# A change to a kernel

A Trainium2 kernel in raw Bass for eight cores. Each change is traced through the code before it is run; then its result is given, and at the end why.

## The inputs

The reference program's inputs, by name, type and shape, before any split over the cores:

~~~text
r_num_features: float32 [2048, 13]
r_cat_features: int32 [2048, 26]
L0_rec_W_num: float32 [13, 64]
L0_rec_b_num: float32 [13, 64]
L0_rec_cat_tables: float32 [26, 1250, 64]
L0_rec_W_Q: float32 [3, 64, 64]
L0_rec_W_K: float32 [3, 64, 64]
L0_rec_W_V: float32 [3, 64, 64]
L0_rec_W_O: float32 [3, 64, 64]
L0_rec_W_Res: float32 [3, 64, 64]
L0_rec_W_final: float32 [1, 2496]
L0_rec_b_final: float32 [1]
~~~

## The kernel

This version passes the check below.

~~~python
from contextlib import ExitStack
import concourse.bass as bass
from concourse import mybir
F32 = mybir.dt.float32
I32 = mybir.dt.int32
U32 = mybir.dt.uint32
ALU = mybir.AluOpType
ACT = mybir.ActivationFunctionType
AX = mybir.AxisListType.X
B, NUM_NUM, NUM_CAT, VOCAB = 2048, 13, 26, 1250
E, L, H = 64, 3, 2
F = NUM_NUM + NUM_CAT
D = E // H
SCALE = float(D) ** -0.5
P = 128
CORES = 8
PER_CORE = B // CORES
J = 3
T = 2
G = 2
TOK = J * F
HALF = P // G
QROWS = HALF + F
GROUP = T * J
GROUPS = -(-PER_CORE // GROUP)
CHUNKS = -(-GROUPS // G)
NT = G * T
COLS = CHUNKS * NT
CAT_ROWS = J * NUM_CAT
NUM_ROWS = J * NUM_NUM
MAIN_GROUP = 2 * CAT_ROWS // 3
REST_GROUP = CAT_ROWS - MAIN_GROUP
WIDE = G * MAIN_GROUP
RESTS = 2 * G
assert RESTS * REST_GROUP == WIDE and CHUNKS % 2 == 0
PAIRS = CHUNKS // 2
PARTS, ROWS = 1, GROUPS * J
ZROWS = CHUNKS * J
AHEAD, PAST = 3, 4
STEPS = range(-AHEAD, CHUNKS + PAST)
def groups_in(c):
    return min(G, GROUPS - c * G)
def rows_in(c):
    return HALF * (groups_in(c) - 1) + F
def recsys_attention(nc, num, cat, tables, w_key, w_val, wres_t, w_fin, b_fin, out):
    with ExitStack() as ctx:
        def sb(name, shape, dt=F32):
            return ctx.enter_context(nc.sbuf_tensor(name, shape, dt))
        def bank(name):
            return ctx.enter_context(nc.psum_tensor(name, [P, 512], F32))
        def sem(name):
            return ctx.enter_context(nc.semaphore(name))
        def each_layer(name, layers=L):
            return [sem(f"{name}{n}") for n in range(layers)]
        key_in = sb("key_in", [E, L, T + 1, E])
        wk_sb, wq_sb = key_in[:, :, 0:T, :], key_in[:, :, T, :]
        val_in = sb("val_in", [E, L, T + 1, E])
        wv_sb, wo_sb = val_in[:, :, 0:T, :], val_in[:, :, T, :]
        key_w = sb("key_w", [P, L, H, E])
        val_w = sb("val_w", [P, L - 1, H, E])
        res_w = sb("res_w", [P, L - 1, E])
        fin_in = sb("fin_in", [E, F + T * E])
        fin_w, wres_sb = fin_in[:, 0:F], fin_in[:, F:]
        mixed_w = sb("mixed_w", [E, H, T, E])
        out_w = sb("out_w", [P, H, F])
        skip_w = sb("skip_w", [P, F])
        fin_b = sb("fin_b", [ZROWS, 1])
        ident = sb("ident", [P, P])
        same = sb("same", [P, J])
        halves = sb("halves", [P, T])
        pairs = sb("pairs", [QROWS, G])
        cat_sb = sb("cat_sb", [CAT_ROWS, COLS + 1], I32)
        cat_all = sb("cat_all", [CAT_ROWS, COLS + 1])
        cat_f, base_f = cat_all[:, 0:COLS], cat_all[:, COLS:]
        neg_f = sb("neg_f", [CAT_ROWS, COLS])
        row_f = sb("row_f", [CAT_ROWS, COLS])
        main_f, main_neg = [sb(name, [WIDE, CHUNKS * T]) for name in ("main_f", "main_neg")]
        main_base = sb("main_base", [WIDE, 1])
        row_main = sb("row_main", [WIDE, CHUNKS, T], U32)
        row_rest = sb("row_rest", [WIDE, PAIRS, T], U32)
        slide = sb("slide", [CAT_ROWS, 2 * MAIN_GROUP + WIDE])
        slide_rest = sb("slide_rest", [CAT_ROWS, 2 * MAIN_GROUP + WIDE])
        num_in = sb("num_in", [G * NUM_ROWS, CHUNKS * T + 2 * E])
        num_sb, num_w, num_b = num_in[:, 0:CHUNKS * T], num_in[:, CHUNKS * T:CHUNKS * T + E], num_in[:, CHUNKS * T + E:]
        tok_main = sb("tok_main", [WIDE, CHUNKS, T, E])
        tok_rest = sb("tok_rest", [WIDE, PAIRS, T, E])
        tok_num = sb("tok_num", [G * NUM_ROWS, 2, T, E])
        tok_mul = sb("tok_mul", [G * NUM_ROWS, T, E])
        x = [sb(f"x{n}", [P, 2, G, TOK]) for n in range(L)]
        keys = [sb(f"keys{n}", [P, G, J, H, F]) for n in range(L)]
        vals = [sb(f"vals{n}", [TOK, T, G, H, E]) for n in range(L - 1)]
        probs = [[sb(f"probs{n}", [QROWS, T, H, J, F])] for n in range(L - 1)]
        probs.append([sb(f"probs{L - 1}_{k}", [QROWS, T, H, J, F]) for k in range(2)])
        top = [sb(f"top{n}", [QROWS, T, H, J]) for n in range(L)]
        den = [sb(f"den{n}", [QROWS, T, H, J]) for n in range(L)]
        inv = [sb(f"inv{n}", [QROWS, T, H, J]) for n in range(L)]
        mix = [sb(f"mix{n}", [TOK, T * H, J, G, F]) for n in range(L - 1)]
        worth = sb("worth", [QROWS, T, H, J, F])
        gain = sb("gain", [QROWS, T, H, J, F])
        skip = sb("skip", [P, G, J, F])
        num_h = sb("num_h", [QROWS, T, H, J])
        part_h = sb("part_h", [QROWS, T, H, J])
        partial = sb("partial", [QROWS, T, CHUNKS, J])
        partial_skip = sb("partial_skip", [P, G, CHUNKS, J])
        z, size, ez, y = [sb(name, [ZROWS, G, T]) for name in ("z", "size", "ez", "y")]
        ps_key, ps_x = bank("ps_key"), bank("ps_x")
        ps_ty = ctx.enter_context(nc.psum_tensor("ps_ty", [P, G, 512], F32))
        ps_y = ps_ty[:, 1, :]
        ps_s = ctx.enter_context(nc.psum_tensor("ps_s", [P, T, 512], F32))
        ps_val = ctx.enter_context(nc.psum_tensor("ps_val", [P, T, 512], F32))
        kq_loaded = sem("kq_loaded")
        vo_loaded = sem("vo_loaded")
        res_loaded = sem("res_loaded")
        num_loaded = sem("num_loaded")
        fin_loaded = sem("fin_loaded")
        cat_loaded = sem("cat_loaded")
        blank = sem("blank")
        masks_made = sem("masks_made")
        key_prod = sem("key_prod")
        val_prod = sem("val_prod")
        out_prod = sem("out_prod")
        mixed_kept = sem("mixed_kept")
        key_kept = sem("key_kept")
        val_kept = sem("val_kept")
        out_kept = sem("out_kept")
        idx_step = sem("idx_step")
        slides_made = sem("slides_made")
        main_placed = sem("main_placed")
        rest_placed = sem("rest_placed")
        main_step = sem("main_step")
        rest_idx = sem("rest_idx")
        zeroed = sem("zeroed")
        mul_done = sem("mul_done")
        num_ready = sem("num_ready")
        main_in = [sem(f"main_in{k}") for k in range(4)]
        rest_in = [sem(f"rest_in{k}") for k in range(2)]
        x_turned = sem("x_turned")
        x_ready = each_layer("x_ready")
        key_done = each_layer("key_done")
        key_ready = each_layer("key_ready")
        val_done = each_layer("val_done")
        val_ready = each_layer("val_ready")
        s_done = each_layer("s_done")
        top_ready = each_layer("top_ready")
        sub_ready = each_layer("sub_ready")
        exp_ready = each_layer("exp_ready")
        den_ready = each_layer("den_ready")
        inv_ready = each_layer("inv_ready")
        p_ready = each_layer("p_ready", L - 1)
        r_done = each_layer("r_done", L - 1)
        t_done = each_layer("t_done", L - 1)
        mix_ready = each_layer("mix_ready", L - 1)
        y_done = each_layer("y_done", L - 1)
        gain_ready = sem("gain_ready")
        skip_ready = sem("skip_ready")
        skip_summed = sem("skip_summed")
        num_done = sem("num_done")
        part_done = sem("part_done")
        fin_done = sem("fin_done")
        z_done = sem("z_done")
        e_done = sem("e_done")
        y_step = sem("y_step")
        written = sem("written")
        tab_rows = tables.rearrange("c v e -> (c v) e")
        TURNED = G * TOK + G * TOK % 2
        TILES = ((0, HALF), (HALF, TOK))
        last_l = L - 1
        MAIN_IDX_MADE = 4
        def chunks_at(i):
            return [i - lag if 0 <= i - lag < CHUNKS else None for lag in range(-AHEAD, PAST + 1)]
        def tokens_of(n, c):
            return x[n][:, c % 2, 0:groups_in(c)].rearrange("p g x -> p (g x)")
        def probs_of(n, c):
            return probs[n][c % len(probs[n])]
        def token_cols(c):
            return slice(c % 2 * G * TOK, (c % 2 + 1) * G * TOK)
        with nc.Block() as block:
            @block.sync
            def _(sp):
                sp.dma_start(cat_sb[:], cat).then_inc(cat_loaded, 16)
                sp.dma_start(val_in[:], w_val).then_inc(vo_loaded, 16)
                sp.dma_start(fin_in[:], w_fin).then_inc(fin_loaded, 16)
                for t in range(T):
                    sp.dma_start(res_w[E * t:E * (t + 1)], wres_t.rearrange("l i o -> i l o")).then_inc(res_loaded, 16)
                sp.wait_ge(y_step, 6)
                for g in range(G):
                    n = CHUNKS - (g >= groups_in(CHUNKS - 1))
                    sp.dma_start(out[0:GROUPS * J].rearrange("(s j) t -> s j t", j=J)[g:g + G * (n - 1) + 1:G],
                                 y[0:n * J, g, :]).then_inc(written, 16)
                sp.wait_ge(written, 16 * G)
            @block.gpsimd
            def _(pool):
                def gather_main(c, t):
                    if c >= 4:
                        pool.wait_ge(x_turned, c - 3)
                    pool.indirect_dma_start(
                        out=tok_main[:, c, t, :], out_offset=None, in_=tab_rows,
                        in_offset=bass.IndirectOffsetOnAxis(ap=row_main[:, c, t:t + 1], axis=0),
                    ).then_inc(main_in[c % 4], 16)
                def gather_rest(m, t):
                    if m >= 2:
                        pool.wait_ge(x_turned, 2 * m - 3)
                    pool.indirect_dma_start(
                        out=tok_rest[:, m, t, :], out_offset=None, in_=tab_rows,
                        in_offset=bass.IndirectOffsetOnAxis(ap=row_rest[:, m, t:t + 1], axis=0),
                    ).then_inc(rest_in[m % 2], 16)
                def gather_next(i, k):
                    m, odd = (i + 3) // 2, (i + 3) % 2
                    if 1 <= m < PAIRS:
                        if odd == 0:
                            if k < 2:
                                gather_main(2 * m, k)
                            else:
                                gather_rest(m, 0)
                        elif k == 0:
                            gather_rest(m, 1)
                        else:
                            gather_main(2 * m + 1, k - 1)
                def multiply_numbers(c):
                    if c:
                        pool.wait_ge(num_ready, c)
                    nc.gpsimd.tensor_tensor(
                        tok_mul[:], num_w.unsqueeze(1).to_broadcast([G * NUM_ROWS, T, E]),
                        num_sb[:, c * T:(c + 1) * T].unsqueeze(2).to_broadcast([G * NUM_ROWS, T, E]),
                        ALU.mult).then_inc(mul_done, 1)
                def add_bias(c):
                    pool.wait_ge(mul_done, c + 1)
                    if c >= 2:
                        pool.wait_ge(x_turned, c - 1)
                    nc.gpsimd.tensor_tensor(tok_num[:, c % 2], tok_mul[:],
                                            num_b.unsqueeze(1).to_broadcast([G * NUM_ROWS, T, E]), ALU.add).then_inc(num_ready, 1)
                def multiply_skip(c):
                    pool.wait_ge(x_ready[last_l], c + 1)
                    if c:
                        pool.wait_ge(skip_summed, c)
                    ng = groups_in(c)
                    nc.gpsimd.tensor_tensor(skip[:, 0:ng].rearrange("p g j f -> p (g j) f"),
                                            x[last_l][:, c % 2, 0:ng].rearrange("p g (j f) -> p (g j) f", j=J),
                                            skip_w[:].unsqueeze(1).to_broadcast([P, ng * J, F]), ALU.mult).then_inc(skip_ready, 1)
                def multiply_worth(c):
                    pool.wait_ge(val_ready[last_l], c + 1)
                    pool.wait_ge(exp_ready[last_l], c + 1)
                    if c:
                        pool.wait_ge(num_done, c)
                    rows = rows_in(c)
                    nc.gpsimd.tensor_tensor(gain[0:rows].rearrange("p t h j k -> p (t h j k)"),
                                            probs_of(last_l, c)[0:rows].rearrange("p t h j k -> p (t h j k)"),
                                            worth[0:rows].rearrange("p t h j k -> p (t h j k)"), ALU.mult).then_inc(gain_ready, 1)
                nc.gpsimd.memset(slide[:], 0.0).then_inc(slides_made, 1)
                pool.wait_ge(slides_made, 1)
                nc.gpsimd.affine_select(out=slide[:], in_=slide[:], compare_op=ALU.not_equal, fill=1.0, base=-MAIN_GROUP,
                                        pattern=[[1, 2 * MAIN_GROUP + WIDE]], channel_multiplier=-1).then_inc(slides_made, 1)
                pool.wait_ge(slides_made, 2)
                nc.gpsimd.affine_select(out=slide_rest[:], in_=slide[:], compare_op=ALU.is_ge, fill=0.0, base=-MAIN_GROUP,
                                        pattern=[[0, 2 * MAIN_GROUP + WIDE]], channel_multiplier=1).then_inc(slides_made, 1)
                nc.gpsimd.memset(ident[:], 0.0)
                nc.gpsimd.memset(same[:], 1.0).then_inc(blank, 1)
                pool.wait_ge(blank, 1)
                nc.gpsimd.affine_select(out=ident[:], in_=ident[:], compare_op=ALU.not_equal, fill=1.0, base=0,
                                        pattern=[[-1, P]], channel_multiplier=1)
                nc.gpsimd.affine_select(out=same[:], in_=same[:], compare_op=ALU.is_ge, fill=0.0, base=0,
                                        pattern=[[-F, J]], channel_multiplier=1).then_inc(blank, 1)
                pool.wait_ge(blank, 2)
                nc.gpsimd.affine_select(out=same[:], in_=same[:], compare_op=ALU.is_ge, fill=0.0, base=F - 1,
                                        pattern=[[F, J]], channel_multiplier=-1).then_inc(masks_made, 1)
                pool.wait_ge(main_step, MAIN_IDX_MADE)
                for t in range(T):
                    gather_main(0, t)
                pool.wait_ge(rest_idx, 1)
                for t in range(T):
                    gather_rest(0, t)
                pool.wait_ge(num_loaded, 16)
                multiply_numbers(0)
                add_bias(0)
                for t in range(T):
                    gather_main(1, t)
                for i in STEPS:
                    ahead3, ahead2, ahead1, this, past1, past2, past3, past4 = chunks_at(i)
                    gather_next(i, 0)
                    if ahead2:
                        multiply_numbers(ahead2)
                        add_bias(ahead2)
                    if past2 is not None:
                        multiply_skip(past2)
                    gather_next(i, 1)
                    if past3 is not None:
                        multiply_worth(past3)
                    gather_next(i, 2)
                for k in range(4):
                    pool.wait_ge(main_in[k], 16 * T * len(range(k, CHUNKS, 4)))
                for k in range(2):
                    pool.wait_ge(rest_in[k], 16 * T * len(range(k, PAIRS, 2)))
            @block.tensor
            def _(pe):
                def turn(c):
                    ng, m = groups_in(c), c // 2
                    x = ps_x[:, token_cols(c)].rearrange("p (g x) -> p g x", g=G)
                    pe.wait_ge(main_in[c % 4], 16 * T * (c // 4 + 1))
                    if c % 2 == 0:
                        pe.wait_ge(rest_in[m % 2], 16 * T * (m // 2 + 1))
                    pe.wait_ge(num_ready, c + 1)
                    if c:
                        pe.wait_ge(x_ready[0], c)
                    nc.tensor.transpose(x[:, :, 0:MAIN_GROUP], tok_main[:, c].rearrange("p t e -> p (t e)"), ident[0:WIDE, 0:WIDE])
                    if c % 2 == 0:
                        nc.tensor.transpose(ps_x[:, 0:RESTS * TOK].rearrange("p (n x) -> p n x", n=RESTS)[:, :, MAIN_GROUP:CAT_ROWS],
                                            tok_rest[:, m].rearrange("p t e -> p (t e)"), ident[0:WIDE, 0:WIDE])
                    rows = ng * NUM_ROWS
                    nc.tensor.transpose(x[:, 0:ng, CAT_ROWS:TOK], tok_num[0:rows, c % 2].rearrange("p t e -> p (t e)"),
                                        ident[0:rows, 0:rows]).then_inc(x_turned, 1)
                def project_keys(n, c):
                    for h in range(H):
                        for t in range(T):
                            half = slice(E * t, E * (t + 1))
                            last = nc.tensor.matmul(ps_key[half, h * G * TOK:h * G * TOK + groups_in(c) * TOK],
                                                    key_w[half, n, h, :], tokens_of(n, c)[half],
                                                    start=True, stop=True, skip_group_check=True)
                    last.then_inc(key_done[n], 1)
                def project_values(n, c):
                    for g in range(groups_in(c)):
                        for t in range(T):
                            half = slice(E * t, E * (t + 1))
                            for first, end in TILES:
                                last = nc.tensor.matmul(ps_val[first:end, t, g * H * E:(g + 1) * H * E], x[n][half, c % 2, g, first:end],
                                                        val_w[half, n, :, :].rearrange("p h e -> p (h e)"),
                                                        start=True, stop=True, skip_group_check=True)
                    last.then_inc(val_done[n], 1)
                def project_worth(c):
                    for h in range(H):
                        for g in range(groups_in(c)):
                            for t in range(T):
                                half = slice(E * t, E * (t + 1))
                                last = nc.tensor.matmul(ps_val[HALF * g:HALF * g + F, t, h * TOK:(h + 1) * TOK], out_w[half, h, :],
                                                        x[last_l][half, c % 2, g, :], start=True, stop=True, skip_group_check=True)
                    last.then_inc(val_done[last_l], 1)
                def turn_probs(n, c):
                    for t in range(T):
                        for h in range(H):
                            k = TURNED + (t * H + h) * F
                            for g in range(groups_in(c)):
                                rows = slice(HALF * g, HALF * g + F)
                                for first, end in TILES:
                                    last = nc.tensor.matmul(ps_ty[first:end, g, k:k + F],
                                                            probs[n][0][rows, t, h, :, :].rearrange("p j k -> p (j k)")[:, first:end],
                                                            ident[rows, rows], start=(g == 0), stop=True, skip_group_check=True)
                    last.then_inc(t_done[n], 1)
                def score(n, c):
                    for j in range(J):
                        for g in range(groups_in(c)):
                            for t in range(T):
                                half = slice(E * t, E * (t + 1))
                                to = ps_s[HALF * g:HALF * g + F, t, 0:H * TOK].rearrange("p (h j k) -> p h j k", h=H, j=J)
                                last = nc.tensor.matmul(to[:, :, j, :],
                                                        x[n][half, c % 2, g, j * F:(j + 1) * F],
                                                        keys[n][half, g, j, :, :],
                                                        start=True, stop=True, skip_group_check=True)
                    last.then_inc(s_done[n], 1)
                def skip_into(n, c):
                    for t in range(T):
                        half = slice(E * t, E * (t + 1))
                        last = nc.tensor.matmul(ps_y[half, 0:groups_in(c) * TOK], res_w[half, n, :], tokens_of(n, c)[half],
                                                start=True, stop=False, skip_group_check=True)
                    last.then_inc(r_done[n], 1)
                def mix_values(n, c):
                    for g in range(groups_in(c)):
                        for h in range(H):
                            for t in range(T):
                                last = nc.tensor.matmul(ps_y[E * t:E * (t + 1), g * TOK:(g + 1) * TOK], vals[n][:, t, g, h, :],
                                                        mix[n][:, t * H + h, :, g, :],
                                                        start=False, stop=(h == H - 1), skip_group_check=True)
                    last.then_inc(y_done[n], 1)
                def wait(s, count):
                    if count > 0:
                        pe.wait_ge(s, count)
                pe.wait_ge(idx_step, 1)
                pe.wait_ge(slides_made, 2)
                for of, to in ((cat_all[0:MAIN_GROUP, 0:COLS].rearrange("p (c g t) -> p g c t", g=G, t=T), ps_x[0:WIDE, 0:CHUNKS * T]),
                               (base_f[0:MAIN_GROUP].unsqueeze(1).to_broadcast([MAIN_GROUP, G, 1]), ps_s[0:WIDE, 1, 0:1])):
                    for g in range(G):
                        first = MAIN_GROUP * (1 - g)
                        last = nc.tensor.matmul(to, slide[0:MAIN_GROUP, first:first + WIDE], of[:, g],
                                                start=(g == 0), stop=(g == G - 1), skip_group_check=True)
                    last.then_inc(main_placed, 1)
                pe.wait_ge(kq_loaded, 16)
                for h, ps in enumerate((ps_key, ps_ty[:, 0, :])):
                    rows = slice(D * h, D * (h + 1))
                    for n in range(L):
                        last = nc.tensor.matmul(ps[:, n * E:(n + 1) * E], wk_sb[rows, n, :, :].rearrange("o t i -> o (t i)"),
                                                wq_sb[rows, n, :], start=True, stop=True, skip_group_check=True)
                    last.then_inc(key_prod, 1)
                pe.wait_ge(idx_step, 5)
                pe.wait_ge(slides_made, 3)
                for k in range(RESTS):
                    first = 2 * MAIN_GROUP - k * REST_GROUP
                    last = nc.tensor.matmul(ps_y[0:WIDE, 0:PAIRS * T], slide_rest[:, first:first + WIDE],
                                            row_f[:].rearrange("p (m k t) -> p k m t", k=RESTS, t=T)[:, k],
                                            start=(k == 0), stop=(k == RESTS - 1), skip_group_check=True)
                last.then_inc(rest_placed, 1)
                pe.wait_ge(vo_loaded, 16)
                for h in range(H):
                    ps = ps_val[:, h, :]
                    rows = slice(D * h, D * (h + 1))
                    for n in range(L - 1):
                        nc.tensor.matmul(ps[:, n * E:(n + 1) * E], wv_sb[rows, n, :, :].rearrange("o t i -> o (t i)"),
                                         wo_sb[rows, n, :], start=True, stop=True, skip_group_check=True)
                    nc.tensor.matmul(ps[0:E, (L - 1) * E:L * E], wo_sb[rows, L - 1, :], wv_sb[rows, L - 1, 0, :],
                                     start=True, stop=True, skip_group_check=True).then_inc(val_prod, 1)
                pe.wait_ge(masks_made, 1)
                pe.wait_ge(main_step, MAIN_IDX_MADE)
                turn(0)
                pe.wait_ge(fin_loaded, 16 * 2)
                pe.wait_ge(mixed_kept, 1)
                for h in range(H):
                    nc.tensor.matmul(ps_s[:, 0, h * F:(h + 1) * F], mixed_w[:, h, :, :].rearrange("e t i -> e (t i)"), fin_w,
                                     start=True, stop=True, skip_group_check=True)
                nc.tensor.matmul(ps_s[:, 0, H * F:(H + 1) * F], wres_sb, fin_w,
                                 start=True, stop=True, skip_group_check=True).then_inc(out_prod, 1)
                keys_taken, values_taken, turned_taken, y_taken = (key_kept, H), (mixed_kept, 1), (rest_idx, 1), (rest_idx, 1)
                scores_taken = (out_kept, 1)
                for i in STEPS:
                    ahead3, ahead2, ahead1, this, past1, past2, past3, past4 = chunks_at(i)
                    if past3 is not None:
                        pe.wait_ge(out_kept, 1)
                        wait(*values_taken)
                        project_worth(past3)
                        values_taken = (val_ready[last_l], past3 + 1)
                    if past2 is not None:
                        wait(*y_taken)
                        pe.wait_ge(x_ready[1], past2 + 1)
                        skip_into(1, past2)
                        y_taken = (x_ready[2], past2 + 1)
                    if this is not None:
                        pe.wait_ge(x_ready[0], this + 1)
                        pe.wait_ge(key_ready[0], this + 1)
                        wait(*scores_taken)
                        score(0, this)
                        scores_taken = (sub_ready[0], this + 1)
                    if past2 is not None:
                        wait(*turned_taken)
                        pe.wait_ge(p_ready[1], past2 + 1)
                        pe.wait_ge(r_done[1], past2 + 1)
                        turn_probs(1, past2)
                        turned_taken = (mix_ready[1], past2 + 1)
                    if this is not None:
                        wait(*values_taken)
                        project_values(0, this)
                        values_taken = (val_ready[0], this + 1)
                    if past1 is not None:
                        wait(*keys_taken)
                        pe.wait_ge(x_ready[1], past1 + 1)
                        project_keys(1, past1)
                        keys_taken = (key_ready[1], past1 + 1)
                    if ahead1:
                        turn(ahead1)
                    if past2 is not None:
                        pe.wait_ge(val_ready[1], past2 + 1)
                        pe.wait_ge(mix_ready[1], past2 + 1)
                        mix_values(1, past2)
                    if past1 is not None:
                        pe.wait_ge(x_ready[1], past1 + 1)
                        pe.wait_ge(key_ready[1], past1 + 1)
                        wait(*scores_taken)
                        score(1, past1)
                        scores_taken = (sub_ready[1], past1 + 1)
                    if this is not None:
                        pe.wait_ge(res_loaded, 16 * T)
                        wait(*y_taken)
                        pe.wait_ge(x_ready[0], this + 1)
                        skip_into(0, this)
                        y_taken = (x_ready[1], this + 1)
                    if past2 is not None:
                        wait(*keys_taken)
                        pe.wait_ge(x_ready[2], past2 + 1)
                        project_keys(2, past2)
                        keys_taken = (key_ready[2], past2 + 1)
                    if this is not None:
                        wait(*turned_taken)
                        pe.wait_ge(p_ready[0], this + 1)
                        pe.wait_ge(r_done[0], this + 1)
                        turn_probs(0, this)
                        turned_taken = (mix_ready[0], this + 1)
                    if past1 is not None:
                        wait(*values_taken)
                        project_values(1, past1)
                        values_taken = (val_ready[1], past1 + 1)
                    if ahead1 is not None:
                        wait(*keys_taken)
                        pe.wait_ge(x_ready[0], ahead1 + 1)
                        project_keys(0, ahead1)
                        keys_taken = (key_ready[0], ahead1 + 1)
                    if past2 is not None:
                        pe.wait_ge(x_ready[2], past2 + 1)
                        pe.wait_ge(key_ready[2], past2 + 1)
                        wait(*scores_taken)
                        score(2, past2)
                        scores_taken = (sub_ready[2], past2 + 1)
                    if this is not None:
                        pe.wait_ge(val_ready[0], this + 1)
                        pe.wait_ge(mix_ready[0], this + 1)
                        mix_values(0, this)
                pe.wait_ge(fin_done, CHUNKS)
                pe.wait_ge(skip_summed, CHUNKS)
                pe.wait_ge(x_ready[0], CHUNKS)
                ps_z = ps_x[0:ZROWS, 0:G * T].rearrange("p (g t) -> p g t", g=G)
                for t in range(T):
                    nc.tensor.matmul(ps_z[:, :, t], partial[:, t, :, :].rearrange("p s j -> p (s j)"), pairs[:],
                                     start=(t == 0), stop=False, skip_group_check=True)
                for g in range(G):
                    last = nc.tensor.matmul(ps_z[:, g, :], partial_skip[:, g, :, :].rearrange("p s j -> p (s j)"), halves[:],
                                            start=False, stop=True, skip_group_check=True)
                last.then_inc(z_done, 1)
            @block.scalar
            def _(act):
                def copy(to, of):
                    return nc.scalar.activation(to, of, ACT.Copy)
                def take_x(c):
                    ng = groups_in(c)
                    act.wait_ge(x_turned, c + 1)
                    copy(x[0][:, c % 2, 0:ng].rearrange("p g (j f) -> p g j f", j=J),
                         ps_x[:, token_cols(c)].rearrange("p (g f j) -> p g j f", g=G, j=J)[:, 0:ng]).then_inc(x_ready[0], 1)
                def take_y(n, c):
                    act.wait_ge(y_done[n], c + 1)
                    if n + 1 == last_l and c >= 2:
                        act.wait_ge(skip_ready, c - 1)
                    copy(tokens_of(n + 1, c), ps_y[:, 0:groups_in(c) * TOK]).then_inc(x_ready[n + 1], 1)
                def take_keys(n, c):
                    ng = groups_in(c)
                    act.wait_ge(key_done[n], c + 1)
                    copy(keys[n][:, 0:ng].rearrange("p g j h k -> p h (g j) k"),
                         ps_key[:, 0:H * G * TOK].rearrange("p (h n k) -> p h n k", h=H, k=F)[:, :, 0:ng * J]).then_inc(key_ready[n], 1)
                def take_values(n, c):
                    ng = groups_in(c)
                    act.wait_ge(val_done[n], c + 1)
                    copy(vals[n][:, :, 0:ng].rearrange("p t g h e -> p t (g h e)"), ps_val[0:TOK, :, 0:ng * H * E]).then_inc(val_ready[n], 1)
                def take_worth(c):
                    rows = rows_in(c)
                    act.wait_ge(val_done[last_l], c + 1)
                    if c:
                        act.wait_ge(gain_ready, c)
                    copy(worth[0:rows].rearrange("p t h j k -> p t (h j k)"), ps_val[0:rows, :, 0:H * TOK]).then_inc(val_ready[last_l], 1)
                def spread(n, c, js=range(J)):
                    act.wait_ge(t_done[n], c + 1)
                    for j in js:
                        last = nc.scalar.activation(mix[n][:, :, j, 0:groups_in(c), :].rearrange("p n g q -> p g n q"),
                                                    ps_ty[0:TOK, 0:groups_in(c), TURNED:TURNED + T * H * F].rearrange("p g (n q) -> p g n q", q=F),
                                                    ACT.Copy, scale=same[0:TOK, j:j + 1])
                    if j == J - 1:
                        last.then_inc(mix_ready[n], 1)
                def exponentials(n, c):
                    rows = rows_in(c)
                    act.wait_ge(sub_ready[n], c + 1)
                    nc.scalar.activation(probs_of(n, c)[0:rows], probs_of(n, c)[0:rows], ACT.Exp, scale=SCALE).then_inc(exp_ready[n], 1)
                act.dma_start(key_in[:], w_key).then_inc(kq_loaded, 16)
                act.dma_start(num_in[:], num).then_inc(num_loaded, 16)
                act.dma_start(fin_b[:], b_fin[0:ZROWS]).then_inc(fin_loaded, 16)
                act.wait_ge(masks_made, 1)
                take_x(0)
                for i in STEPS:
                    ahead3, ahead2, ahead1, this, past1, past2, past3, past4 = chunks_at(i)
                    if past1 is not None:
                        take_y(0, past1)
                    if past3 is not None:
                        take_worth(past3)
                        exponentials(2, past3)
                    if past2 is not None:
                        spread(1, past2)
                    if this is not None:
                        exponentials(0, this)
                    if past1 is not None:
                        take_keys(1, past1)
                    if past2 is not None:
                        take_y(1, past2)
                    if this is not None:
                        take_values(0, this)
                    if ahead1:
                        take_x(ahead1)
                    if past2 is not None:
                        take_keys(2, past2)
                    if this is not None:
                        spread(0, this, (0,))
                    if past1 is not None:
                        exponentials(1, past1)
                    if this is not None:
                        spread(0, this, range(1, J))
                    if past1 is not None:
                        take_values(1, past1)
                    if ahead1 is not None:
                        take_keys(0, ahead1)
                act.wait_ge(y_step, 2)
                nc.scalar.activation(ez[:], size[:], ACT.Exp, scale=-1.0).then_inc(e_done, 1)
            @block.vector
            def _(dve):
                def sums(n, c):
                    rows = rows_in(c)
                    dve.wait_ge(exp_ready[n], c + 1)
                    nc.vector.tensor_reduce(den[n][0:rows].rearrange("p t h j -> p (t h j)"),
                                            probs_of(n, c)[0:rows].rearrange("p t h j k -> p (t h j) k"), AX, ALU.add).then_inc(den_ready[n], 1)
                def invert(n, c):
                    rows = rows_in(c)
                    dve.wait_ge(den_ready[n], c + 1)
                    nc.vector.reciprocal(inv[n][0:rows], den[n][0:rows]).then_inc(inv_ready[n], 1)
                def probabilities(n, c):
                    rows = rows_in(c)
                    dve.wait_ge(inv_ready[n], c + 1)
                    whole = probs[n][0][0:rows].rearrange("p t h j k -> p (t h j) k")
                    nc.vector.tensor_tensor(whole, whole,
                                            inv[n][0:rows].rearrange("p t h j -> p (t h j)").unsqueeze(2).to_broadcast([rows, T * H * J, F]),
                                            ALU.mult).then_inc(p_ready[n], 1)
                def maxima(n, c):
                    rows = rows_in(c)
                    dve.wait_ge(s_done[n], c + 1)
                    nc.vector.tensor_reduce(top[n][0:rows].rearrange("p t h j -> p t (h j)"),
                                            ps_s[0:rows, :, 0:J * H * F].rearrange("p t (r k) -> p t r k", k=F),
                                            AX, ALU.max).then_inc(top_ready[n], 1)
                def subtract(n, c):
                    rows = rows_in(c)
                    dve.wait_ge(top_ready[n], c + 1)
                    nc.vector.tensor_tensor(probs_of(n, c)[0:rows].rearrange("p t h j k -> p t (h j) k"),
                                            ps_s[0:rows, :, 0:J * H * F].rearrange("p t (r k) -> p t r k", k=F),
                                            top[n][0:rows].rearrange("p t h j -> p t (h j)").unsqueeze(3).to_broadcast([rows, T, H * J, F]),
                                            ALU.subtract).then_inc(sub_ready[n], 1)
                def skip_logits(c):
                    ng = groups_in(c)
                    dve.wait_ge(skip_ready, c + 1)
                    nc.vector.tensor_reduce(partial_skip[:, 0:ng, c, :], skip[:, 0:ng], AX, ALU.add).then_inc(skip_summed, 1)
                def head_logits(c):
                    rows = rows_in(c)
                    dve.wait_ge(gain_ready, c + 1)
                    nc.vector.tensor_reduce(num_h[0:rows].rearrange("p t h j -> p (t h j)"),
                                            gain[0:rows].rearrange("p t h j k -> p (t h j) k"), AX, ALU.add).then_inc(num_done, 1)
                def head_means(c):
                    rows = rows_in(c)
                    dve.wait_ge(inv_ready[last_l], c + 1)
                    dve.wait_ge(num_done, c + 1)
                    nc.vector.tensor_tensor(part_h[0:rows], num_h[0:rows], inv[last_l][0:rows], ALU.mult).then_inc(part_done, 1)
                def add_heads(c):
                    rows = rows_in(c)
                    dve.wait_ge(part_done, c + 1)
                    nc.vector.tensor_tensor(partial[0:rows, :, c, :], part_h[0:rows, :, 0, :], part_h[0:rows, :, 1, :],
                                            ALU.add).then_inc(fin_done, 1)
                dve.wait_ge(cat_loaded, 16)
                nc.vector.tensor_copy(cat_all[:], cat_sb[:]).then_inc(idx_step, 1)
                dve.wait_ge(main_placed, 1)
                ps_main = ps_x[0:WIDE, 0:CHUNKS * T]
                nc.vector.tensor_scalar(main_neg[:], ps_main, 0.0, float(VOCAB), ALU.is_lt, ALU.mult).then_inc(main_step, 1)
                dve.wait_ge(main_step, 1)
                nc.vector.tensor_tensor(main_f[:], ps_main, main_neg[:], ALU.add).then_inc(main_step, 1)
                dve.wait_ge(main_placed, 2)
                nc.vector.tensor_copy(main_base[:], ps_s[0:WIDE, 1, 0:1])
                dve.wait_ge(main_step, 2)
                nc.vector.tensor_scalar(main_f[:], main_f[:], 0.0, float(VOCAB - 1), ALU.max, ALU.min).then_inc(main_step, 1)
                dve.wait_ge(main_step, 3)
                nc.vector.tensor_scalar(row_main[:].rearrange("p c t -> p (c t)"), main_f[:], main_base[:, 0:1], None, ALU.add).then_inc(main_step, 1)
                nc.vector.tensor_scalar(neg_f[:], cat_f, 0.0, float(VOCAB), ALU.is_lt, ALU.mult).then_inc(idx_step, 1)
                dve.wait_ge(idx_step, 2)
                nc.vector.tensor_tensor(neg_f[:], cat_f, neg_f[:], ALU.add).then_inc(idx_step, 1)
                dve.wait_ge(idx_step, 3)
                nc.vector.tensor_scalar(row_f[:], neg_f[:], 0.0, float(VOCAB - 1), ALU.max, ALU.min).then_inc(idx_step, 1)
                dve.wait_ge(idx_step, 4)
                nc.vector.tensor_scalar(row_f[:], row_f[:], base_f, None, ALU.add).then_inc(idx_step, 1)
                for a in (halves, pairs, partial, partial_skip, ps_s):
                    last = nc.vector.memset(a[:], 0.0)
                last.then_inc(zeroed, 1)
                dve.wait_ge(rest_placed, 1)
                nc.vector.tensor_copy(row_rest[:].rearrange("p m t -> p (m t)"), ps_y[0:WIDE, 0:PAIRS * T]).then_inc(rest_idx, 1)
                dve.wait_ge(zeroed, 1)
                for t in range(T):
                    nc.vector.memset(halves[E * t:E * (t + 1), t:t + 1], 1.0)
                for g in range(G):
                    nc.vector.memset(pairs[HALF * g:HALF * g + F, g:g + 1], 1.0)
                for h, ps in enumerate((ps_key, ps_ty[:, 0, :])):
                    dve.wait_ge(key_prod, h + 1)
                    for t in range(T):
                        half = slice(E * t, E * (t + 1))
                        last = nc.vector.tensor_copy(key_w[half, :, h, :], ps[half, 0:L * E].rearrange("p (n x) -> p n x", n=L))
                    last.then_inc(key_kept, 1)
                for h in range(H):
                    dve.wait_ge(val_prod, h + 1)
                    last = nc.vector.tensor_copy(val_w[:, :, h, :], ps_val[:, h, 0:(L - 1) * E].rearrange("p (n x) -> p n x", n=L - 1))
                last.then_inc(val_kept, 1)
                for h in range(H):
                    last = nc.vector.tensor_copy(mixed_w[:, h, :, :], ps_val[0:E, h, (L - 1) * E:L * E].unsqueeze(1).to_broadcast([E, T, E]))
                last.then_inc(mixed_kept, 1)
                dve.wait_ge(out_prod, 1)
                nc.vector.tensor_copy(out_w[:].rearrange("p h f -> p (h f)"), ps_s[:, 0, 0:H * F])
                nc.vector.tensor_copy(skip_w[:], ps_s[:, 0, H * F:(H + 1) * F]).then_inc(out_kept, 1)
                for i in STEPS:
                    ahead3, ahead2, ahead1, this, past1, past2, past3, past4 = chunks_at(i)
                    if this is not None:
                        maxima(0, this)
                        subtract(0, this)
                    if past4 is not None:
                        head_logits(past4)
                        head_means(past4)
                        add_heads(past4)
                    if this is not None:
                        sums(0, this)
                        invert(0, this)
                        probabilities(0, this)
                    if past1 is not None:
                        maxima(1, past1)
                        subtract(1, past1)
                    if past3 is not None:
                        sums(2, past3)
                        invert(2, past3)
                    if past2 is not None:
                        skip_logits(past2)
                    if past1 is not None:
                        sums(1, past1)
                        invert(1, past1)
                        probabilities(1, past1)
                    if past2 is not None:
                        maxima(2, past2)
                        subtract(2, past2)
                dve.wait_ge(fin_loaded, 16 * 2)
                dve.wait_ge(z_done, 1)
                nc.vector.tensor_scalar(z[:].rearrange("p g t -> p (g t)"), ps_x[0:ZROWS, 0:G * T], fin_b[:, 0:1], None, ALU.add).then_inc(y_step, 1)
                dve.wait_ge(y_step, 1)
                nc.vector.scalar_tensor_tensor(out=size[:], in0=z[:], scalar=-1.0, in1=z[:], op0=ALU.mult, op1=ALU.max).then_inc(y_step, 1)
                dve.wait_ge(e_done, 1)
                nc.vector.tensor_scalar(y[:], ez[:], 1.0, None, ALU.add).then_inc(y_step, 1)
                nc.vector.scalar_tensor_tensor(out=z[:], in0=z[:], scalar=0.0, in1=ez[:], op0=ALU.is_ge,
                                               op1=ALU.max).then_inc(y_step, 1)
                dve.wait_ge(y_step, 3)
                nc.vector.reciprocal(size[:], y[:]).then_inc(y_step, 1)
                dve.wait_ge(y_step, 5)
                nc.vector.tensor_tensor(y[:], z[:], size[:], ALU.mult).then_inc(y_step, 1)
def kernel(**inputs):
    import numpy as np
    import concourse.bacc as bacc
    from concourse.bass_utils import run_bass_kernel_spmd as run
    a = {k.removeprefix("L0_rec_"): np.asarray(v) for k, v in inputs.items()}
    order = np.minimum(np.arange(COLS * J), PER_CORE - 1)
    def by_category(x):
        return np.ascontiguousarray(x[order].reshape(COLS, J, NUM_CAT).transpose(2, 1, 0).reshape(CAT_ROWS, COLS))
    def by_number(x):
        return np.ascontiguousarray(x[order].reshape(CHUNKS, G, T, J, NUM_NUM).transpose(1, 4, 3, 0, 2).reshape(G * NUM_ROWS, CHUNKS * T))
    fin = a["W_final"].reshape(F, E)
    shared = {
        "tables": a["cat_tables"],
        "w_key": np.stack([a["W_K"]] * T + [a["W_Q"]]).transpose(2, 1, 0, 3),
        "w_val": np.stack([a["W_V"]] * T + [a["W_O"].transpose(0, 2, 1)]).transpose(2, 1, 0, 3),
        "wres_t": a["W_Res"][:L - 1].transpose(0, 2, 1),
        "w_fin": np.concatenate([fin[NUM_NUM:].T, fin[:NUM_NUM].T] + [a["W_Res"][L - 1]] * T, axis=1),
        "b_fin": np.repeat(a["b_final"][None], ROWS, axis=0),
    }
    shared = {k: np.ascontiguousarray(v) for k, v in shared.items()}
    base = np.repeat(np.arange(NUM_CAT, dtype=np.int32) * VOCAB, J)[:, None]
    num_weights = np.concatenate([np.repeat(a[name], J, axis=0) for name in ("W_num", "b_num")], axis=1)
    num_weights = np.concatenate([num_weights] * G)
    cores = []
    for c in range(CORES):
        mine = slice(c * PER_CORE, (c + 1) * PER_CORE)
        cores.append({"num": np.concatenate([by_number(a["r_num_features"][mine]), num_weights], axis=1),
                      "cat": np.concatenate([by_category(a["r_cat_features"][mine]), base], axis=1)} | shared)
    nc = bacc.Bacc("TRN2", target_bir_lowering=False, num_devices=CORES)
    args = [nc.dram_tensor(f"in_{name}", x.shape, mybir.dt.from_np(x.dtype), kind="ExternalInput").ap() for name, x in cores[0].items()]
    args.append(nc.dram_tensor("out_y", (ROWS, PARTS * T), F32, kind="ExternalOutput").ap())
    recsys_attention(nc, *args)
    r = run(nc, [{f"in_{k}": v for k, v in x.items()} for x in cores], core_ids=list(range(CORES)))
    def in_order(y):
        rows = np.asarray(y).reshape(ROWS, PARTS, T).transpose(1, 0, 2).reshape(-1, T)[:GROUPS * J]
        return rows.reshape(GROUPS, J, T).transpose(0, 2, 1).reshape(-1)[:PER_CORE]
    return np.ascontiguousarray(np.concatenate([in_order(x["out_y"]) for x in r.results]))
~~~

## The check

Each version is built for the chip and then run in the instruction-level simulator with its race detector on. The run must end, and the outputs must be finite and agree with the reference within bounds. A version can fail by a data race, a semaphore race, a deadlock, NaN or inf, wrong values, a read of memory that it has not written, or a refusal by the build. The simulator fills memory that was never written with NaN and refuses most reads of bytes that still belong to an earlier tile.

## Change 1, to the kernel above

~~~diff
--- before.py
+++ after.py
@@ -276,15 +276,21 @@
                     gather_main(1, t)
                 for i in STEPS:
                     ahead3, ahead2, ahead1, this, past1, past2, past3, past4 = chunks_at(i)
+                    if this is not None:
+                        pool.wait_ge(val_done[0], this + 1)
                     gather_next(i, 0)
                     if ahead2:
                         multiply_numbers(ahead2)
                         add_bias(ahead2)
+                    if past1 is not None:
+                        pool.wait_ge(s_done[1], past1 + 1)
+                    gather_next(i, 1)
                     if past2 is not None:
                         multiply_skip(past2)
-                    gather_next(i, 1)
                     if past3 is not None:
                         multiply_worth(past3)
+                    if past2 is not None:
+                        pool.wait_ge(s_done[2], past2 + 1)
                     gather_next(i, 2)
                 for k in range(4):
                     pool.wait_ge(main_in[k], 16 * T * len(range(k, CHUNKS, 4)))
@@ -483,17 +489,17 @@
                         wait(*values_taken)
                         project_values(1, past1)
                         values_taken = (val_ready[1], past1 + 1)
+                    if past2 is not None:
+                        pe.wait_ge(x_ready[2], past2 + 1)
+                        pe.wait_ge(key_ready[2], past2 + 1)
+                        wait(*scores_taken)
+                        score(2, past2)
+                        scores_taken = (sub_ready[2], past2 + 1)
                     if ahead1 is not None:
                         wait(*keys_taken)
                         pe.wait_ge(x_ready[0], ahead1 + 1)
                         project_keys(0, ahead1)
                         keys_taken = (key_ready[0], ahead1 + 1)
-                    if past2 is not None:
-                        pe.wait_ge(x_ready[2], past2 + 1)
-                        pe.wait_ge(key_ready[2], past2 + 1)
-                        wait(*scores_taken)
-                        score(2, past2)
-                        scores_taken = (sub_ready[2], past2 + 1)
                     if this is not None:
                         pe.wait_ge(val_ready[0], this + 1)
                         pe.wait_ge(mix_ready[0], this + 1)
@@ -568,21 +574,18 @@
                         exponentials(0, this)
                     if past1 is not None:
                         take_keys(1, past1)
-                    if past2 is not None:
-                        take_y(1, past2)
-                    if this is not None:
-                        take_values(0, this)
                     if ahead1:
                         take_x(ahead1)
                     if past2 is not None:
+                        take_y(1, past2)
+                    if this is not None:
+                        take_values(0, this)
+                    if past2 is not None:
                         take_keys(2, past2)
                     if this is not None:
-                        spread(0, this, (0,))
+                        spread(0, this)
                     if past1 is not None:
                         exponentials(1, past1)
-                    if this is not None:
-                        spread(0, this, range(1, J))
-                    if past1 is not None:
                         take_values(1, past1)
                     if ahead1 is not None:
                         take_keys(0, ahead1)
@@ -691,8 +694,10 @@
                         subtract(0, this)
                     if past4 is not None:
                         head_logits(past4)
+                    if past3 is not None:
+                        sums(2, past3)
+                    if past4 is not None:
                         head_means(past4)
-                        add_heads(past4)
                     if this is not None:
                         sums(0, this)
                         invert(0, this)
@@ -700,18 +705,18 @@
                     if past1 is not None:
                         maxima(1, past1)
                         subtract(1, past1)
+                    if past4 is not None:
+                        add_heads(past4)
                     if past3 is not None:
-                        sums(2, past3)
                         invert(2, past3)
                     if past2 is not None:
                         skip_logits(past2)
+                        maxima(2, past2)
+                        subtract(2, past2)
                     if past1 is not None:
                         sums(1, past1)
                         invert(1, past1)
                         probabilities(1, past1)
-                    if past2 is not None:
-                        maxima(2, past2)
-                        subtract(2, past2)
                 dve.wait_ge(fin_loaded, 16 * 2)
                 dve.wait_ge(z_done, 1)
                 nc.vector.tensor_scalar(z[:].rearrange("p g t -> p (g t)"), ps_x[0:ZROWS, 0:G * T], fin_b[:, 0:1], None, ALU.add).then_inc(y_step, 1)
~~~

### Trace

1. Hunks in diff order.
- Pool loop: adds waits on `val_done[0]`, `s_done[1]` and `s_done[2]`; `gather_next(i, 1)` moves before `multiply_skip`.
- PE: `score(2, past2)` moves before `project_keys(0, ahead1)`; touches `ps_s`, `ps_key`, `keys[2]`.
- ACT: `take_x(ahead1)` moves before `take_y(1)` and `take_values(0)`; `spread(0)` becomes one call before `exponentials(1)`.
- DVE: `sums(2)` moves before `head_means`; `add_heads` moves after `subtract(1)`; `maxima(2)`/`subtract(2)` move before `sums(1)`. Touches `den[2]`, `inv[2]`, `part_h`, `probs`, `ps_s`.
- No shape, slot or allocation changes. GROUPS = 43, CHUNKS = 22, PAIRS = 11, STEPS -3..25.

2. Pool wait one: `pool.wait_ge(val_done[0], this + 1)`. Can PE reach `project_values(0, i)` without pool step i? At i=0 it needs `x_ready[0]`≥1, `key_ready[0]`≥1, `out_kept` and `mixed_kept`, all from the prologue or step -1. At i=10 it follows `project_worth(7)`, whose readout `take_worth(7)` needs `gain_ready`≥7, from `multiply_worth(6)` in pool step 9. `turn_probs(1, 8)` needs `p_ready[1]`≥9, from DVE step 9. At i=21 the pattern is the same; from 22 on the wait is absent. No cycle.

3. Pool wait two: `s_done[1]`≥past1+1. `score(1, past1)` follows `turn(i+1)`. Does that turn need a gather now held back? Step i gathers chunk i+3, so chunk i+1 was issued in step i-2. For i+1=2m, `gather_rest(m, 1)` is issued in step i-1 at k=0. `add_bias(i+1)` is also in step i-1. At i=0, `gather_main(1)` precedes the loop and `add_bias(1)` is in step -1. `turn(2)` at step 1 needs rest(1,1), issued in step 0 after `val_done[0]`≥1, already shown reachable. `score(1)` also needs `sub_ready[0]`≥i+1, at the head of DVE step i. Closed.

4. Pool wait three: `s_done[2]`≥past2+1. `score(2)` needs `key_ready[2]`, `x_ready[2]` and `sub_ready[1]`≥past1+1. DVE issues `subtract(1)` before `skip_logits`, so it does not need this step's `multiply_skip`. `head_logits(past4)` needs pool step i-1 only. At i=23 the count is 22, which PE reaches. The three semaphores each have one increment per chunk from PE, so no wait is met by competing increments.

5. Gathers: `gather_main(c)` keeps `x_turned`≥c-3; with c=i+3 that is turn(i-1), in PE step i-2. The buffers are indexed by c or m, and the shared `main_in[c % 4]` counts remain protected by the same wait.

6. PE swap. `score(2)` uses `ps_s` after `wait(*scores_taken)` = `sub_ready[1]`; `project_keys(0)` writes `ps_key` after `key_ready[2]`. Could `take_keys(0, ahead1)` overwrite keys in use? `key_done[0]` comes after `score(0, this)`, and the Trainium skill's TensorE page states that matmuls complete in program order. Closed.

7. ACT order. `take_x(i+1)` waits for a turn that PE issues before `mix_values(1)`, so placing it before `take_y(1)` matches. `project_values(1)` waits `val_ready[0]`, and `take_values(0)` precedes the later ACT blocks. `skip_into(0)` waits `x_ready[2]`, given by `take_y(1)` without anything later. The whole `spread(0)` waits `t_done[0]`, whose `p_ready[0]` comes from early DVE work. PE then touches `ps_ty` only in `mix_values(0)`, after `mix_ready[0]`. So bank 1 (`ps_y` too) has no collision.

8. DVE `sums(2, c)` now writes `den[2]` before `head_means`' `inv_ready` wait. Can `invert(2, c-1)` still be reading it? `sums` waits `exp_ready[2]`≥c+1; ACT got there after `sub_ready[2]`≥c+1, incremented by `subtract(2, c)`, issued after `invert(2, c-1)` in step i-1. The Trainium skill's PSUM page makes the VectorE queue strict FIFO, and this instruction starts only after that later completion. This holds for c=1, 10 and 21.

9. `invert(2, past3)` overwrites `inv[2]`, read by `head_means(past4)`. `den_ready` no longer orders this, since `sums(2)` is earlier; `add_heads`' `dve.wait_ge(part_done, c + 1)` sits before `invert` and closes it. For `part_h`, `head_means(c)` waits `num_done`, from `head_logits(c)`, issued after `add_heads(c-1)`.

10. `probs[2][c % 2]`: `subtract(2, i-2)` replaces chunk i-4. `head_logits(i-4)` waited `gain_ready`, so pool's read is done; `sums(2, i-4)` was closed by `den_ready`. `probs[1]` is rewritten only after `score(1, past1)`, behind `turn_probs(1, past2)`. `subtract(2)` before `sums(1)` needs only `score(2)`, which needs no `p_ready[1]` of this step.

11. Tail: `fin_done` and `skip_summed` each still reach 22; `add_heads(21)` runs at i=25. Values are the same arithmetic.

12. No fault was found. The riskiest new access is `invert(2)` writing `inv[2]` with `sums(2)` moved ahead; the `part_done` wait in `add_heads` closes it. The forecast is a pass, with remaining risk in a missed wait cycle.

Verdict before the run: it passes the check (chance of passing: 91 in 100).

### Result

The version passed the check. It also gave the right result on a Trainium2 chip.

## Why change 1 passed

A near version failed with a data race:

~~~text
RaceCondition: Single-core race (core 0)
WRITE(inv2) without proper synchronization with prior op READ(inv2) which is DVE instruction #78, but this WRITE is only synchronized with DVE instructions through #77.
Prior Instruction I-5157 : DVE TensorTensor wait:S[num_done]>=1 out=[dt.float32@part_h_set:[[12, 103], [1, 12]]] in=[dt.float32@num_h_set:[[12, 103], [1, 12]], dt.float32@inv2_set:[[12, 103], [1, 12]]] op=AluOpType.mult  update:S[part_done]++1
Current Instruction I-5161 : DVE Reciprocal wait:S[den_ready2]>=2 out=[dt.float32@inv2_set:[[12, 103], [1, 12]]] in=[dt.float32@den2_set:[[12, 103], [1, 12]]]  update:S[inv_ready2]++1
~~~

From that version to this one:

~~~diff
--- before.py
+++ after.py
@@ -701,7 +701,4 @@
                     if this is not None:
                         sums(0, this)
-                    if past3 is not None:
-                        invert(2, past3)
-                    if this is not None:
                         invert(0, this)
                         probabilities(0, this)
@@ -711,4 +708,6 @@
                     if past4 is not None:
                         add_heads(past4)
+                    if past3 is not None:
+                        invert(2, past3)
                     if past2 is not None:
                         skip_logits(past2)
~~~

The place most easily broken is `inv[2]`. `head_means(past4)` reads it and `invert(2, past3)` overwrites it. `sums(2, past3)` now stands before `head_means`, so `den_ready[2]` tells `invert` nothing about that read. What keeps it right is `add_heads(past4)` ahead of `invert`: its `dve.wait_ge(part_done, c + 1)` holds the DVE queue until `head_means` has completed.

Up to i=22, other waits between the two also cover the read, such as `den_ready[0]` before `invert(0, this)` and `top_ready[1]` before `subtract(1, past1)`. At i=23 and 24 both `this` and `past1` are None, so `part_done` is the only one.

The near version placed `invert(2, past3)` right after `sums(0, this)`, ahead of `invert(0, this)` and `add_heads`. Its message names I-5157, the `head_means` of chunk 0 (`num_done>=1`, DVE #78), against I-5161, the Reciprocal of chunk 1 waiting `den_ready2>=2`. That wait reaches only #77, likely `sums(2, 1)`, queued just before #78.

The message shows that queue order alone does not count as completion. The VectorE skill page says only that the DRAIN does not make a same-engine read-after-write safe; this pair is write-after-read, so the message is what decides it here. The near version on a chip: not run.

The trace in hindsight. The forecast was right. Step 9 decided it: it saw that `den_ready` had lost its hold and found the `part_done` wait.

Step 10 is false in "needs only `score(2)`". `subtract(2)` itself waits `top_ready[2]`, and `maxima(2)` and `subtract(2)` queue behind `skip_logits(past2)`, which waits `skip_ready`. That comes from `multiply_skip(past2)`, behind Pool's `s_done[1]` wait. Neither `score(1, past1)` nor `multiply_skip(past2)` needs this step's `sums(1)`, so the conclusion of no cycle stands.

The run settles the doubt about a missed wait cycle left in step 12. No step rested on left-out lines.

To carry over. When a reduction is moved ahead of another VectorE instruction, its semaphore no longer covers that instruction: for each later overwrite of what that instruction reads, find a wait on it or on a compute instruction queued after it, or an explicit drain between the two, and check the last steps, where optional blocks vanish.
